# Scratch instructions added after semaphore waits in the attention and feed-forward blocks

A Trainium2 kernel in raw Bass, reviewed for correctness before it was run.

## The reference

~~~python
import numpy as np
import jax
import jax.numpy as jnp
def _softmax(x, axis=-1):
    return jax.nn.softmax(x, axis=axis)
def _gelu(x):
    return jax.nn.gelu(x, approximate=True)
def _silu(x):
    return jax.nn.silu(x)
def _sigmoid(x):
    return jax.nn.sigmoid(x)
def _layernorm(x, axis=-1, eps=1e-05):
    m = jnp.mean(x, axis=axis, keepdims=True)
    v = jnp.var(x, axis=axis, keepdims=True)
    return (x - m) / jnp.sqrt(v + eps)
def _scatter_add(tgt, idx, src, axis=0):
    return tgt.at[idx].add(src)
def _segment_sum(src, seg, n):
    return jax.ops.segment_sum(src, seg, n)
kernel_name = 'mk_seq_postln_d1_jaxref_r4_94e149'
def setup_inputs(seed: int=0):
    np.random.seed(seed)
    _w = jnp.asarray
    def _L0_attn_setup():
        import jax, jax.numpy as jnp
        import numpy as np
        EMBED_DIM = 256
        NUM_HEADS = 16
        def quat_norm(q, eps=1e-06):
            r, i, j, k = jnp.split(q, 4, axis=-1)
            n = jnp.sqrt(r * r + i * i + j * j + k * k + eps)
            return jnp.concatenate([r / n, i / n, j / n, k / n], axis=-1)
        def quat_linear(x, W, b):
            B, T, D = x.shape
            D4 = D // 4
            xs = x.reshape(B, T, 4, D4)
            A = jnp.einsum('btcd,wdo->btcwo', xs, W) + b
            r = A[:, :, 0, 0] - A[:, :, 1, 1] - A[:, :, 2, 2] - A[:, :, 3, 3]
            i = A[:, :, 1, 0] + A[:, :, 0, 1] + A[:, :, 3, 2] - A[:, :, 2, 3]
            j = A[:, :, 2, 0] - A[:, :, 3, 1] + A[:, :, 0, 2] + A[:, :, 1, 3]
            k = A[:, :, 3, 0] + A[:, :, 2, 1] - A[:, :, 1, 2] + A[:, :, 0, 3]
            return jnp.concatenate([r, i, j, k], axis=-1)
        key = jax.random.key(seed)
        ks = jax.random.split(key, 10)
        B, T, D = (2, 512, EMBED_DIM)
        D4 = D // 4
        s = 0.02
        x = jax.random.normal(ks[0], (B, T, D), dtype=jnp.float32)
        def proj(kw, kb):
            W = jax.random.normal(kw, (4, D4, D4), dtype=jnp.float32) * s
            b = jax.random.normal(kb, (4, D4), dtype=jnp.float32) * s
            return (W, b)
        qW, qb = proj(ks[1], ks[2])
        kW, kb = proj(ks[3], ks[4])
        vW, vb = proj(ks[5], ks[6])
        oW, ob = proj(ks[7], ks[8])
        J = jax.random.normal(ks[9], (D,), dtype=jnp.float32) * 0.01
        return {'x': x, 'qW': qW, 'qb': qb, 'kW': kW, 'kb': kb, 'vW': vW, 'vb': vb, 'oW': oW, 'ob': ob, 'J': J}
    _L0_attn_in = _L0_attn_setup()
    def _L0_ffn_setup():
        import jax, jax.numpy as jnp
        import numpy as np
        E = 16
        G = 4
        EPG = E // G
        K = 4
        TOPK_GROUP = 2
        PER_GROUP_K = K // TOPK_GROUP
        def _route(xf, router_w, correction_bias):
            S = xf.shape[0]
            logits = xf @ router_w.T
            scores = jax.nn.sigmoid(logits)
            sb = scores + correction_bias
            grp_top = jax.lax.top_k(sb.reshape(S, G, EPG), PER_GROUP_K)[0]
            group_scores = grp_top.sum(axis=-1)
            _, group_idx = jax.lax.top_k(group_scores, TOPK_GROUP)
            group_mask = jnp.zeros((S, G), sb.dtype).at[jnp.arange(S)[:, None], group_idx].set(1.0)
            score_mask = jnp.broadcast_to(group_mask[:, :, None], (S, G, EPG)).reshape(S, E)
            masked = jnp.where(score_mask > 0, sb, -jnp.inf)
            _, topk_idx = jax.lax.top_k(masked, K)
            w = jnp.take_along_axis(scores, topk_idx, axis=1)
            w = w / (w.sum(axis=-1, keepdims=True) + 1e-20)
            return (topk_idx, w, scores)
        key = jax.random.key(seed)
        ks = jax.random.split(key, 9)
        B, T, C, H, HS = (2, 256, 256, 64, 512)
        std = 0.02
        return {'x': jax.random.normal(ks[0], (B, T, C), jnp.float32), 'router_w': jax.random.normal(ks[1], (E, C), jnp.float32) * std, 'correction_bias': jnp.zeros((E,), jnp.float32), 'gate_w': jax.random.normal(ks[2], (E, C, H), jnp.float32) * std, 'up_w': jax.random.normal(ks[3], (E, C, H), jnp.float32) * std, 'down_w': jax.random.normal(ks[4], (E, H, C), jnp.float32) * std, 'shared_gate_w': jax.random.normal(ks[5], (HS, C), jnp.float32) * std, 'shared_up_w': jax.random.normal(ks[6], (HS, C), jnp.float32) * std, 'shared_down_w': jax.random.normal(ks[7], (C, HS), jnp.float32) * std}
    _L0_ffn_in = _L0_ffn_setup()
    _d = {'L0_attn_x': _L0_attn_in['x'], 'L0_attn_qW': _L0_attn_in['qW'], 'L0_attn_qb': _L0_attn_in['qb'], 'L0_attn_kW': _L0_attn_in['kW'], 'L0_attn_kb': _L0_attn_in['kb'], 'L0_attn_vW': _L0_attn_in['vW'], 'L0_attn_vb': _L0_attn_in['vb'], 'L0_attn_oW': _L0_attn_in['oW'], 'L0_attn_ob': _L0_attn_in['ob'], 'L0_attn_J': _L0_attn_in['J'], 'L0_ffn_router_w': _L0_ffn_in['router_w'], 'L0_ffn_correction_bias': _L0_ffn_in['correction_bias'], 'L0_ffn_gate_w': _L0_ffn_in['gate_w'], 'L0_ffn_up_w': _L0_ffn_in['up_w'], 'L0_ffn_down_w': _L0_ffn_in['down_w'], 'L0_ffn_shared_gate_w': _L0_ffn_in['shared_gate_w'], 'L0_ffn_shared_up_w': _L0_ffn_in['shared_up_w'], 'L0_ffn_shared_down_w': _L0_ffn_in['shared_down_w']}
    _x0 = _d['L0_attn_x']
    _d['L0_attn_x'] = jax.random.normal(jax.random.fold_in(jax.random.key(seed), 1), (16, 1024, 256), dtype=_x0.dtype)
    del _x0
    return _d
def reference(L0_attn_x, L0_attn_qW, L0_attn_qb, L0_attn_kW, L0_attn_kb, L0_attn_vW, L0_attn_vb, L0_attn_oW, L0_attn_ob, L0_attn_J, L0_ffn_router_w, L0_ffn_correction_bias, L0_ffn_gate_w, L0_ffn_up_w, L0_ffn_down_w, L0_ffn_shared_gate_w, L0_ffn_shared_up_w, L0_ffn_shared_down_w):
    def _L0_attn_ref(x, qW, qb, kW, kb, vW, vb, oW, ob, J):
        import jax, jax.numpy as jnp
        import numpy as np
        EMBED_DIM = 256
        NUM_HEADS = 16
        def quat_norm(q, eps=1e-06):
            r, i, j, k = jnp.split(q, 4, axis=-1)
            n = jnp.sqrt(r * r + i * i + j * j + k * k + eps)
            return jnp.concatenate([r / n, i / n, j / n, k / n], axis=-1)
        def quat_linear(x, W, b):
            B, T, D = x.shape
            D4 = D // 4
            xs = x.reshape(B, T, 4, D4)
            A = jnp.einsum('btcd,wdo->btcwo', xs, W) + b
            r = A[:, :, 0, 0] - A[:, :, 1, 1] - A[:, :, 2, 2] - A[:, :, 3, 3]
            i = A[:, :, 1, 0] + A[:, :, 0, 1] + A[:, :, 3, 2] - A[:, :, 2, 3]
            j = A[:, :, 2, 0] - A[:, :, 3, 1] + A[:, :, 0, 2] + A[:, :, 1, 3]
            k = A[:, :, 3, 0] + A[:, :, 2, 1] - A[:, :, 1, 2] + A[:, :, 0, 3]
            return jnp.concatenate([r, i, j, k], axis=-1)
        B, T, D = x.shape
        H = NUM_HEADS
        Dh = D // H
        scale = Dh ** (-0.5)
        q = quat_norm(quat_linear(x, qW, qb))
        k = quat_norm(quat_linear(x, kW, kb))
        v = quat_linear(x, vW, vb)
        q_ = q.reshape(B, T, H, Dh)
        k_ = k.reshape(B, T, H, Dh)
        v_ = v.reshape(B, T, H, Dh)
        scores = jnp.einsum('bthd,bshd->bhts', q_, k_) * scale
        scores = scores + jnp.mean(jnp.sin(J[:T])) * 0.1
        attn = jax.nn.softmax(scores, axis=-1)
        out = jnp.einsum('bhts,bshd->bthd', attn, v_).reshape(B, T, D)
        return quat_linear(out, oW, ob)
    def _L0_ffn_ref(x, router_w, correction_bias, gate_w, up_w, down_w, shared_gate_w, shared_up_w, shared_down_w):
        import jax, jax.numpy as jnp
        import numpy as np
        E = 16
        G = 4
        EPG = E // G
        K = 4
        TOPK_GROUP = 2
        PER_GROUP_K = K // TOPK_GROUP
        def _route(xf, router_w, correction_bias):
            S = xf.shape[0]
            logits = xf @ router_w.T
            scores = jax.nn.sigmoid(logits)
            sb = scores + correction_bias
            grp_top = jax.lax.top_k(sb.reshape(S, G, EPG), PER_GROUP_K)[0]
            group_scores = grp_top.sum(axis=-1)
            _, group_idx = jax.lax.top_k(group_scores, TOPK_GROUP)
            group_mask = jnp.zeros((S, G), sb.dtype).at[jnp.arange(S)[:, None], group_idx].set(1.0)
            score_mask = jnp.broadcast_to(group_mask[:, :, None], (S, G, EPG)).reshape(S, E)
            masked = jnp.where(score_mask > 0, sb, -jnp.inf)
            _, topk_idx = jax.lax.top_k(masked, K)
            w = jnp.take_along_axis(scores, topk_idx, axis=1)
            w = w / (w.sum(axis=-1, keepdims=True) + 1e-20)
            return (topk_idx, w, scores)
        B, T, C = x.shape
        S = B * T
        xf = x.reshape(S, C)
        sg = xf @ shared_gate_w.T
        su = xf @ shared_up_w.T
        shared_out = jax.nn.silu(sg) * su @ shared_down_w.T
        topk_idx, w, _scores = _route(xf, router_w, correction_bias)
        combine = jnp.zeros((S, E), xf.dtype).at[jnp.arange(S)[:, None], topk_idx].add(w)
        g = jnp.einsum('sc,ech->esh', xf, gate_w)
        u = jnp.einsum('sc,ech->esh', xf, up_w)
        h = jax.nn.silu(g) * u
        hw = h * combine.T[:, :, None]
        routed = jnp.einsum('esh,ehc->sc', hw, down_w)
        return (shared_out + routed).reshape(B, T, C)
    x = L0_attn_x
    x = _layernorm(x + _L0_attn_ref(x, L0_attn_qW, L0_attn_qb, L0_attn_kW, L0_attn_kb, L0_attn_vW, L0_attn_vb, L0_attn_oW, L0_attn_ob, L0_attn_J), axis=-1)
    x = _layernorm(x + _L0_ffn_ref(x, L0_ffn_router_w, L0_ffn_correction_bias, L0_ffn_gate_w, L0_ffn_up_w, L0_ffn_down_w, L0_ffn_shared_gate_w, L0_ffn_shared_up_w, L0_ffn_shared_down_w), axis=-1)
    return x
_drawn_inputs = setup_inputs
def setup_inputs(seed=0):
    import zlib
    import numpy as np
    out = dict(_drawn_inputs(seed))
    spreads = {'L0_ffn_correction_bias': (0.0, 0.8)}
    factors = {'L0_attn_qW': 8.0,
     'L0_attn_qb': 27.069,
     'L0_attn_kW': 8.0,
     'L0_attn_kb': 59.987,
     'L0_attn_vW': 8.0,
     'L0_attn_vb': 4.179,
     'L0_attn_oW': 4.023,
     'L0_ffn_router_w': 8.0,
     'L0_ffn_gate_w': 8.0,
     'L0_ffn_up_w': 8.0,
     'L0_ffn_down_w': 8.0,
     'L0_attn_J': 64.0,
     'L0_ffn_shared_gate_w': 7.5,
     'L0_ffn_shared_up_w': 7.475,
     'L0_ffn_shared_down_w': 7.505}
    for name, (base, spread) in spreads.items():
        noise = np.random.default_rng([zlib.crc32(name.encode()), seed]).standard_normal(out[name].shape)
        drawn = base * np.exp(spread * noise) if base else spread * noise
        out[name] = jnp.asarray(drawn.astype(out[name].dtype))
    for name, factor in factors.items():
        out[name] = (out[name] * factor).astype(out[name].dtype)
    return out
~~~

## The kernel before

This version passed the check below.

Parts that the change does not touch are left out, as marked.

~~~python
from contextlib import ExitStack
import concourse.bass as bass
import numpy as np
from concourse import mybir
ALU = mybir.AluOpType
ACT = mybir.ActivationFunctionType
F32 = mybir.dt.float32
F16 = mybir.dt.float16
BF16 = mybir.dt.bfloat16
AX = mybir.AxisListType.X
P = 128
B, T, D = 16, 1024, 256
HEADS, DH, COMP = 16, 16, 64
NHG = 4
ST = T // P
QS = 256.0
SIGN = {(1, 0): -1.0, (2, 0): -1.0, (3, 0): -1.0, (2, 1): -1.0, (3, 2): -1.0, (1, 3): -1.0}
NTOK = B * T
TB = 512
NTB = NTOK // TB
SUB = TB // P
E, EH, HS = 16, 64, 512
CR, CS = E * EH // P, HS // P
CH = CR + CS
RSQRT = ("x", "half", "y0", "u1", "v1", "y1", "u2", "v2", "y2", "u3", "v3", "y3")
def rsqrt(dve, V, S, rnd, last, y, x, u, eps, scale):
# ... lines 27 to 29 left out
    S.wait(dve, rnd, last)
    step(V.tensor_scalar(u, x, eps, scale, ALU.add, ALU.mult))
    S.wait(dve, rnd, "x")
    step(V.tensor_scalar(y.bitcast(I32), u.bitcast(I32), 1, None, ALU.logical_shift_right))
    S.wait(dve, rnd, "half")
    step(V.tensor_scalar(y.bitcast(I32), y.bitcast(I32), -1.0, float(0x5f3759df), ALU.mult, ALU.add))
    for n in (1, 2, 3):
        S.wait(dve, rnd, f"y{n - 1}")
        step(V.tensor_tensor(x, y, y, ALU.mult))
        S.wait(dve, rnd, f"u{n}")
        step(V.scalar_tensor_tensor(out=x, in0=x, scalar=-0.5, in1=u, op0=ALU.mult, op1=ALU.mult))
        S.wait(dve, rnd, f"v{n}")
        step(V.scalar_tensor_tensor(out=y, in0=x, scalar=1.5, in1=y, op0=ALU.add, op1=ALU.mult))
class Steps:
    def __init__(self, sem, names):
        self.sem, self.at, self.n = sem, {s: i + 1 for i, s in enumerate(names)}, len(names)
    def wait(self, eng, rnd, step):
        eng.wait_ge(self.sem, rnd * self.n + self.at[step])
def small_math(eng, nc, sem):
    count = [0]
    def link(ins):
        ins.then_inc(sem, 1)
        count[0] += 1
        eng.wait_ge(sem, count[0])
    return link, count
def attention(nc, x, qW, qb, kW, kb, vW, vb, oW, ob, J, x1):
    xrows = x.rearrange("b t d -> (b t) d")
    with ExitStack() as ctx:
        def sb(name, shape, dt=F32):
            return ctx.enter_context(nc.sbuf_tensor(name, shape, dt))
        def sem(name):
            return ctx.enter_context(nc.semaphore(name))
        kst = sb("k_stat", [P, 2, HEADS // 2, 2, T], F16)
        qmv = sb("q_mov", [P, 2, HEADS // 2, T], F16)
        vall = sb("v_all", [P, 2, ST, D])
        vstat = sb("v_stat", [P, ST, 4, 2, DH])
        prob = sb("prob", [P, 8, T])
        osb = sb("osb", [P, T])
        rden = sb("rden", [P, 2, 16])
        ot = sb("ot", [P, T])
        ysb = sb("y", [P, 2, ST, D])
        xt = sb("x_tile", [P, 2, D])
        xT = sb("xT", [P, 2, P])
        qkb = sb("qkb", [P, 2, 4, COMP])
        qkn = sb("qkn", [P, 2, 4, COMP])
        n2 = sb("n2", [P, 2, COMP])
        rn = sb("rn", [P, 2, COMP])
        nu = sb("nu", [P, 2, COMP])
        parts = sb("parts", [P, 2, HEADS, 4, DH], F16)
        wqkv = sb("wqkv", [P, 2, 3, D])
        wo = sb("wo", [P, NHG, D])
        bqkv = sb("bqkv", [P, 3, D])
        bo = sb("bo", [P, D])
        id32 = sb("id32", [P, P])
        id16 = sb("id16", [P, P], F16)
        jt = sb("jt", [P, 4])
        st6 = sb("st6", [P, ST, 6])
        mv = sb("mv", [P, ST, 2])
        rstd = sb("rstd", [P, ST])
        ru = sb("ru", [P, ST])
        base = prob[:, 0:3, :].rearrange("p a b -> p (a b)")
        wbase = base[:, 0:768].rearrange("p (m w o) -> p m w o", m=3, w=4)
        wobase = base[:, 768:1024].rearrange("p (w o) -> p w o", w=4)
        bbase = base[:, 1024:2048].rearrange("p (m w o) -> p m w o", m=4, w=4)
        jrow = base[:, 2048:2304]
        jk = base[:, 2304:2560]
        psS = ctx.enter_context(nc.psum_tensor("psS", [P, 2, T], F32))
        psO = ctx.enter_context(nc.psum_tensor("psO", [P, 2, 512], F32))
        pr0 = ctx.enter_context(nc.psum_tensor("pr0", [P, 512], F32))
        pr1 = ctx.enter_context(nc.psum_tensor("pr1", [P, 512], F32))
        pr0h = pr0[:].bitcast(F16)
        pr1h = pr1[:].bitcast(F16)
        w_loaded = sem("w_loaded")
        pool_setup = sem("pool_setup")
        dve_setup = sem("dve_setup")
        act_setup = sem("act_setup")
        x_loaded = [sem(f"x_loaded{k}") for k in range(2)]
        y_loaded = sem("y_loaded")
        y_biased = sem("y_biased")
        x1_stored = sem("x1_stored")
        scores_done = sem("scores_done")
        exp_done = sem("exp_done")
        pv_done = sem("pv_done")
        v_staged = sem("v_staged")
        proj_done = sem("proj_done")
        proj_added = sem("proj_added")
        PE_PREP = Steps(sem("pe_prep"), ["xT", "qk", "v", "qT", "kT"])
        DV_PREP = Steps(sem("dve_prep"), ["xT", "qk", "v", "n2", *RSQRT, "norm", "qhi", "khi0", "khi1", "qlo",
                                          "klo0", "klo1", "qT", "kT0", "kT1"])
        PL_PREP = Steps(sem("pool_prep"), ["sq"])
        DV_LN = Steps(sem("dve_ln"), [f"stats{s}" for s in range(ST)] + [f"mean{s}" for s in range(ST)] + [*RSQRT]
                      + [f"out{s}" for s in range(ST)])
        DV_NORM = Steps(sem("dve_norm"), ["o0", "o1", "r0", "m0", "r1", "m1", "n0", "n1"])
        NW = 6 + 4 + 4 + 1
        block = ctx.enter_context(nc.Block())
        def each_iteration(eng, prologue, body, tail, batch_end=lambda b, par: None):
            def batch(b, par, edge):
                body(b * 4, 0, b, par, edge)
                with eng.Fori(1, NHG) as hg:
                    body(b * 4 + hg, hg, b, par, edge)
                batch_end(b, par)
            prologue()
            batch(0, 0, "first")
            with eng.Fori(0, (B - 2) // 2) as b2:
                for odd in range(2):
                    batch(b2 * 2 + 1 + odd, 1 - odd, "")
            batch(B - 1, 1, "last")
            tail()
        def is_first(hg):
            return isinstance(hg, int)
        OGROUPS = [(1, 0, [(0, 1)], 0), (2, 0, [(1, 0), (2, 1)], 1), (2, 1, [(3, 0)], 1), (4, 0, [(4, 1)], 3),
                   (5, 0, [(5, 1)], 4), (6, 0, [(6, 0), (7, 1)], 5)]
        NOG = len(OGROUPS)
        @block.sync
        def _(sp):
# ... lines 145 to 155 left out
                sp.dma_start(xt[:, k, :], xrows[bass.ds(u * P, P), :]).then_inc(x_loaded[k], 16)
            def prologue():
                for k in range(2):
                    load_x(0, k, k, False)
                with sp.Fori(1, 4) as r:
                    for k in range(2):
                        load_x(r, k, r * 2 + k, True)
            def body(g, hg, b, par, edge):
                if edge != "last":
                    for k in range(2):
                        load_x(g + 4, k, (g + 4) * 2 + k, True)
                if is_first(hg):
                    if edge != "first":
                        sp.wait_ge(x1_stored, b * 16)
                    sp.dma_start(ysb[:, par], token_tiles(xrows, b)).then_inc(y_loaded, 16)
            def token_tiles(rows, b):
                return rows[bass.ds(b * T, T), :].rearrange("(s p) d -> p s d", p=P)
            def store(b, par):
                DV_LN.wait(sp, b, f"out{ST - 1}")
                sp.dma_start(token_tiles(x1, b), ysb[:, par]).then_inc(x1_stored, 16)
            def batch_end(b, par):
                if isinstance(b, int) and b == 0:
                    sp.sem_inc(x1_stored, 16)
                else:
                    store(b - 1, 1 - par)
            def tail():
                store(B - 1, 1)
                sp.wait_ge(x1_stored, 16 * (B + 1))
            each_iteration(sp, prologue, body, tail, batch_end)
        @block.gpsimd
        def _(pool):
            link, _c = small_math(pool, nc, pool_setup)
            link(nc.gpsimd.memset(id32[:], 0.0))
            link(nc.gpsimd.affine_select(out=id32[:], in_=id32[:], compare_op=ALU.not_equal, fill=1.0, base=0,
                                         pattern=[[-1, P]], channel_multiplier=1))
            link(nc.gpsimd.tensor_copy(id16[:], id32[:]))
            for par in range(2):
                link(nc.gpsimd.memset(kst[64:128, par, :, 0, :].bitcast(F32), 0.0))
                link(nc.gpsimd.memset(kst[0:64, par, :, 1, :].bitcast(F32), 0.0))
            assert _c[0] == POOL_SETUP
            pool.wait_ge(dve_setup, DVE_SETUP)
            def prep(u):
                DV_PREP.wait(pool, u, "qk")
                nc.gpsimd.tensor_tensor(qkn[:], qkb[:], qkb[:], ALU.mult).then_inc(PL_PREP.sem, 1)
            def stage_v(g, hg, par, s, first):
                if not first:
                    pool.wait_ge(pv_done, (g - 1) * 2 * ST + 2 * s + 2)
                src = vall[:, par, s, bass.ds(hg * COMP, COMP)].rearrange("p (j d) -> p j d", j=4)
                nc.gpsimd.tensor_copy(vstat[:, s, :, 0, :], src).then_inc(v_staged, 1)
            def prologue():
                with pool.Fori(0, 4) as r:
                    for k in range(2):
                        prep(r * 2 + k)
            def body(g, hg, b, par, edge):
                if is_first(hg):
                    DV_PREP.wait(pool, b * ST + ST - 1, "v")
                for s in range(ST):
                    stage_v(g, hg, par, s, is_first(hg) and edge == "first")
                if edge != "last":
                    prep((g + 4) * 2)
                    prep((g + 4) * 2 + 1)
                if is_first(hg):
                    pool.wait_ge(y_loaded, b * 16 + 16)
                    for s in range(ST):
                        nc.gpsimd.tensor_tensor(ysb[:, par, s], ysb[:, par, s], bo[:], ALU.add).then_inc(y_biased, 1)
            each_iteration(pool, prologue, body, lambda: None)
        @block.scalar
        def _(act):
            act.wait_ge(dve_setup, J_REDUCED)
            nc.scalar.activation(jk, jrow, ACT.Sin).then_inc(act_setup, 1)
            act.wait_ge(dve_setup, J_SUMMED)
            nc.scalar.activation(jt[:, 1:2], jt[:, 0:1], ACT.Exp, scale=0.1 / D).then_inc(act_setup, 1)
            def body(g, hg, b, par, edge):
                for n in range(4 * ST):
                    act.wait_ge(scores_done, g * 32 + n + 1)
                    if n % 4 == 0 and not (is_first(hg) and edge == "first" and n < 8):
                        act.wait_ge(pv_done, g * 2 * ST + (n // 4) * 2 - 2)
                    nc.scalar.activation(prob[:, n % 8, :], psS[:, n % 2, :], ACT.Exp,
                                         scale=DH ** -0.5 / (QS * QS)).then_inc(exp_done, 1)
            each_iteration(act, lambda: None, body, lambda: None)
        @block.vector
        def _(dve):
            V = nc.vector
            link, c = small_math(dve, nc, dve_setup)
            dve.wait_ge(w_loaded, 16 * NW)
            TWO_PI, MAGIC = float(2 * np.pi), 12582912.0
            link(V.tensor_scalar(jk, jrow, 1.0 / TWO_PI, MAGIC, ALU.mult, ALU.add))
            link(V.tensor_scalar(jk, jk, MAGIC, None, ALU.subtract))
            link(V.scalar_tensor_tensor(out=jrow, in0=jk, scalar=-6.28125, in1=jrow, op0=ALU.mult, op1=ALU.add))
            link(V.scalar_tensor_tensor(out=jrow, in0=jk, scalar=-(TWO_PI - 6.28125), in1=jrow, op0=ALU.mult, op1=ALU.add))
            link(V.tensor_scalar(jrow, jrow, 3.1415925, -3.1415925, ALU.min, ALU.max))
            assert c[0] == J_REDUCED
            dve.wait_ge(act_setup, 1)
            link(V.tensor_reduce(jt[:, 0:1], jk, AX, ALU.add))
            assert c[0] == J_SUMMED
            dve.wait_ge(act_setup, 2)
            ec = jt[:, 1:2]
            for i in range(4):
                rows = slice(64 * (i % 2), 64 * (i % 2) + 64)
                for o in range(4):
                    sgn = SIGN.get((i, o), 1.0)
                    cols = slice(o * COMP, o * COMP + COMP)
                    link(V.tensor_scalar(wqkv[rows, i // 2, :, cols], wbase[rows, :, o ^ i, :], sgn, None, ALU.mult))
                    if i == 0 and o == 0:
                        link(V.memset(wo[:], 0.0))
                    for j in range(4):
                        r = slice(32 * j, 32 * j + DH)
                        link(V.tensor_scalar(wo[r, i, cols], wobase[r, o ^ i, :], sgn, None, ALU.mult))
                    for dst, src in ((bqkv[:, :, cols], bbase[:, 0:3, o ^ i, :]), (bo[:, cols], bbase[:, 3, o ^ i, :])):
                        if i == 0:
                            link(V.tensor_copy(dst, src))
                        else:
                            link(V.tensor_tensor(dst, dst, src, ALU.add if sgn > 0 else ALU.subtract))
            link(V.tensor_scalar(bqkv[:, 2], bqkv[:, 2], ec, None, ALU.mult))
            link(V.memset(vstat[:], 1.0))
            link(V.tensor_scalar(vstat[:, :, :, 1, :].rearrange("p s j d -> p (s j) d"), vstat[:, :, :, 1, :].rearrange("p s j d -> p (s j) d"), ec, None, ALU.mult))
            assert c[0] == DVE_SETUP, c[0]
            dve.sem_inc(proj_added, 1)
            def step(S, ins):
                ins.then_inc(S.sem, 1)
            S = DV_PREP
# ... lines 277 to 286 left out
            def prep_v(u, par, s, g):
# ... lines 288 to 290 left out
                step(S, V.scalar_tensor_tensor(out=vall[:, par, s, :], in0=pr0[:, 0:256], scalar=ec, in1=bqkv[:, 2],
                                               op0=ALU.mult, op1=ALU.add))
            def prep_n(u):
                PL_PREP.wait(dve, u, "sq")
                step(S, V.tensor_reduce(n2[:], qkn[:].rearrange("p m c o -> p m o c"), AX, ALU.add))
            def prep_c(u):
                rsqrt(dve, V, S, u, "n2", rn[:], n2[:], nu[:], 1e-6, 1.0 / (QS * QS))
                S.wait(dve, u, RSQRT[-1])
                for_m = rn[:].unsqueeze(2).to_broadcast([P, 2, 4, COMP])
                step(S, V.tensor_tensor(qkn[:], qkb[:], for_m, ALU.mult))
                S.wait(dve, u, "norm")
                q, k = by_head(qkn, 0), by_head(qkn, 1)
                step(S, V.tensor_copy(hi_q, q.unsqueeze(2).to_broadcast([P, HEADS, 2, DH])))
                for t in (0, 2):
                    step(S, V.tensor_copy(parts[:, 1, :, t, :], k))
                S.wait(dve, u, "khi1")
                step(S, V.tensor_tensor(lo_q, q.unsqueeze(2).to_broadcast([P, HEADS, 2, DH]), hi_q, ALU.subtract))
                for t in (1, 3):
                    step(S, V.tensor_tensor(parts[:, 1, :, t, :], k, parts[:, 1, :, 0, :], ALU.subtract))
            def prep_d(u, par, s):
                tok = bass.ds(s * P, P)
                PE_PREP.wait(dve, u, "qT")
                step(S, V.tensor_copy(qmv[:, par, :, tok], pr1h.rearrange("p (a t) -> p a t", t=P)))
                PE_PREP.wait(dve, u, "kT")
                for e in range(2):
                    r = slice(64 * e, 64 * e + 64)
                    step(S, V.tensor_copy(kst[r, par, :, e, tok], pr0h[r].rearrange("p (a t) -> p a t", t=P)))
            def norm(g):
                N = DV_NORM
                for h in range(2):
                    dve.wait_ge(pv_done, g * 2 * ST + 2 * ST - 1 + h)
                    step(N, V.transpose(osb[:, 512 * h:512 * h + 512], psO[:, h, :]))
                for h in range(2):
                    blocks = osb[:, 512 * h:512 * h + 512].rearrange("p (b r) -> p b r", r=32)
                    N.wait(dve, g, f"o{h}")
                    step(N, V.reciprocal(rden[:, h], blocks[:, :, DH]))
                    N.wait(dve, g, f"r{h}")
                    step(N, V.tensor_tensor(blocks, blocks, rden[:, h].unsqueeze(2).to_broadcast([P, 16, 32]), ALU.mult))
                for h in range(2):
                    cols = slice(512 * h, 512 * h + 512)
                    N.wait(dve, g, f"m{h}")
                    step(N, V.transpose(ot[:, cols], osb[:, cols]))
            def add_proj(g, par, i):
                _, bank, items, _ = OGROUPS[i]
                dve.wait_ge(proj_done, g * NOG + i + 1)
                t0, c0 = items[0]
                n = len(items)
                src = (pr1 if bank else pr0)[:, 256 * c0:256 * (c0 + n)]
                dst = ysb[:, par, t0:t0 + n].rearrange("p s d -> p (s d)")
                V.tensor_tensor(dst, dst, src, ALU.add).then_inc(proj_added, 1)
            def ln(n, par):
                dve.wait_ge(proj_added, (n + 1) * NHG * NOG + 1)
                for s in range(ST):
                    step(DV_LN, V.bn_stats(st6[:, s, :], ysb[:, par, s, :]))
                DV_LN.wait(dve, n, f"stats{ST - 1}")
                for s in range(ST):
                    step(DV_LN, V.bn_aggr(mv[:, s, :], st6[:, s, :]))
                rsqrt(dve, V, DV_LN, n, f"mean{ST - 1}", rstd[:], mv[:, :, 1], ru[:], 1e-5, 1.0)
                DV_LN.wait(dve, n, RSQRT[-1])
                for s in range(ST):
                    step(DV_LN, V.tensor_scalar(ysb[:, par, s, :], ysb[:, par, s, :], mv[:, s, 0:1], rstd[:, s:s + 1],
                                                ALU.subtract, ALU.mult))
            def prologue():
                with dve.Fori(0, 4) as r:
                    for k in range(2):
                        u, s = r * 2 + k, r * 2 + k
                        prep_a(u)
                        prep_b(u)
                        prep_v(u, 0, s, None)
                        prep_n(u)
                        prep_c(u)
                        prep_d(u, 0, s)
            def body(g, hg, b, par, edge):
                po = 1 - par if is_first(hg) else par
                nxt = 1 - par
                prep, proj = edge != "last", not (is_first(hg) and edge == "first")
                if proj:
                    norm(g - 1)
                    if not is_first(hg):
                        dve.wait_ge(y_biased, b * ST + ST)
                for k in range(2):
                    u, s = (g + 4) * 2 + k, hg * 2 + k
                    if prep:
                        prep_a(u)
                    if k == 1 and proj:
                        add_proj(g - 1, po, 3)
                    if prep:
                        prep_b(u)
                        prep_v(u, nxt, s, None if edge == "first" else b * NHG * ST)
                    if proj:
                        add_proj(g - 1, po, 4 if k else 0)
                    if prep:
                        prep_n(u)
                    if proj:
                        add_proj(g - 1, po, 5 if k else 1)
                        if k == 0:
                            add_proj(g - 1, po, 2)
                    if prep:
                        prep_c(u)
                        prep_d(u, nxt, s)
                if is_first(hg) and proj:
                    ln(b - 1, po)
            def tail():
# ... lines 394 to 399 left out
        def _(pe):
            pe.wait_ge(dve_setup, DVE_SETUP)
            pe.wait_ge(pool_setup, POOL_SETUP)
            def transposes_x(u, k, r):
                pe.wait_ge(x_loaded[k], r * 16 + 16)
                for a in range(2):
                    mm = pe.transpose(pr0[:, P * a:P * a + P], xt[:, k, P * a:P * a + P], id32[:])
                mm.then_inc(PE_PREP.sem, 1)
            def project(u):
# ... lines 409 to 498 left out
J_REDUCED, J_SUMMED = 5, 6
DVE_SETUP = 6 + 16 * 7 + 1 + 3
POOL_SETUP = 3 + 4
def feed_forward(nc, x1, rw, cb, gw, uw, dw, sgw, suw, sdw, out):
    with ExitStack() as ctx:
        def sb(name, shape, dt=F32):
            return ctx.enter_context(nc.sbuf_tensor(name, shape, dt))
        def ps(name, shape):
            return ctx.enter_context(nc.psum_tensor(name, shape, F32))
        def sem(name):
            return ctx.enter_context(nc.semaphore(name))
        wg = sb("w_gate", [P, 2, CH, P])
        wu = sb("w_up", [P, 2, CH, P])
        wd = sb("w_down", [P, CH, D])
        wr = sb("w_router", [P, 2, E])
        sgl = sb("sg_load", [P, CS, D])
        sul = sb("su_load", [P, CS, D])
        sdl = sb("sd_load", [P, 2, HS])
        rl = sb("r_load", [P, D])
        cbias = sb("c_bias", [P, E])
        id32 = sb("id32b", [P, P])
        idb = sb("idb", [P, P], BF16)
        lower = sb("lower", [P, E, E])
        pick = sb("pick", [P, CR, P], BF16)
        xb = sb("xb", [P, 2, SUB, D])
        xT = sb("xTb", [P, 2, 2, TB])
        cT = sb("cT", [P, 2, TB], BF16)
        sig = sb("sig", [P, 2, TB])
        hid = sb("hid", [P, 2, TB])
        sc = sb("sc", [P, SUB, E])
        sbias = sb("sbias", [P, SUB, E])
        masked = sb("masked", [P, SUB, E])
        w = sb("w", [P, SUB, E])
        mx = sb("mx", [P, SUB * 4, 2])
        mn = sb("mn", [P, SUB * 4, 2])
        tp = sb("tp", [P, 4, SUB * 4])
        gsum = sb("gsum", [P, SUB, 4])
        gmask = sb("gmask", [P, SUB, 4])
        gpen = sb("gpen", [P, SUB, 4])
        cg = sb("cg", [P, 2, SUB, 4, 4])
        ce = sb("ce", [P, 2, SUB, E, E])
        wsum = sb("wsum", [P, SUB])
        comb = sb("comb", [P, SUB, P], BF16)
        y = sb("yb", [P, SUB, D])
        st6 = sb("st6b", [P, SUB, 6])
        mv = sb("mvb", [P, SUB, 2])
        rstd = sb("rstdb", [P, SUB])
        ru = sb("rub", [P, SUB])
        psG, psU, psD = ps("psG", [P, 2, TB]), ps("psU", [P, 2, TB]), ps("psD", [P, 2, TB])
        psC, psF = ps("psC", [P, TB]), ps("psF", [P, TB])
        psFh = psF[:].bitcast(BF16)
        w_loaded = sem("fw_loaded")
        pool_setup, pe_setup, dve_setup = sem("fpool_setup"), sem("fpe_setup"), sem("fdve_setup")
        x_loaded = [sem(f"fx_loaded{k}") for k in range(2)]
        stored = sem("stored")
        PE_F = Steps(sem("pe_front"), ["x0", "x1", "logits", "comb"])
        AC_F = Steps(sem("act_front"), ["x0", "x1", "sigmoid"])
        RSTEPS = ["sb", "mx", "mn", "top1", "t2a", "t2b", "top2", "gsum", "ggt", "geq", "gtie", "gall", "grank",
                  "gmask", "gpen", "m1", "masked", "egt", "eeq", "etie", "eall", "erank", "esel", "w", "ws", "wr", "rec",
                  "comb", "c1", "r1", "c2", "r2", "c3", "cT"]
        DV_F = Steps(sem("dve_front"), RSTEPS)
        PE_C = Steps(sem("pe_chunk"), [f"{n}{c}" for c in range(CH) for n in ("gate", "up", "comb")[:3 if c < CR else 2]])
        down_done = sem("down_done")
        sig_done = sem("sig_done")
        DV_C = Steps(sem("dve_chunk"), [f"{n}{c}" for c in range(CH) for n in ("g", "u", "h")[:3 if c < CR else 2]])
        DV_L = Steps(sem("dve_lnb"), ["y"] + [f"s{i}" for i in range(SUB)] + [f"a{i}" for i in range(SUB)] + [*RSQRT]
                     + [f"n{i}" for i in range(SUB)])
        NW = 4 + 1 + 3 + 1 + 1
        NS = 7
        block = ctx.enter_context(nc.Block())
        def tiles(eng, prologue, main, tail):
            prologue()
            main(0, 0, "first")
            with eng.Fori(0, (NTB - 2) // 2) as h:
                for odd in range(2):
                    main(h * 2 + 1 + odd, 1 - odd, "")
            main(NTB - 1, 1, "last")
            tail()
        def rows(a, i):
            return a[bass.ds(i * TB, TB), :].rearrange("(s p) d -> p s d", p=P)
        def step(S, ins):
            ins.then_inc(S.sem, 1)
        def last_of(c):
            return f"h{c}" if c < CR else f"u{c}"
        @block.sync
        def _(sp):
            def load(i, k):
                sp.dma_start(xb[:, k], rows(x1, i)).then_inc(x_loaded[k], 16)
            def prologue():
                load(0, 0)
                sp.dma_start(rl[0:E], rw).then_inc(w_loaded, 16)
                sp.dma_start(sgl[:], sgw.rearrange("(s p) d -> p s d", p=P)).then_inc(w_loaded, 16)
                sp.dma_start(sul[:], suw.rearrange("(s p) d -> p s d", p=P)).then_inc(w_loaded, 16)
                sp.dma_start(sdl[:], sdw.rearrange("(s p) d -> p s d", p=P)).then_inc(w_loaded, 16)
                sp.dma_start(cbias[:], cb.partition_broadcast(P)).then_inc(w_loaded, 16)
                for src, dst in ((gw, wg), (uw, wu)):
# ... lines 595 to 612 left out
            tiles(sp, prologue, main, tail)
        @block.gpsimd
        def _(pool):
            link, c = small_math(pool, nc, pool_setup)
            link(nc.gpsimd.memset(id32[:], 0.0))
            link(nc.gpsimd.affine_select(out=id32[:], in_=id32[:], compare_op=ALU.not_equal, fill=1.0, base=0,
                                         pattern=[[-1, P]], channel_multiplier=1))
            link(nc.gpsimd.tensor_copy(idb[:], id32[:]))
            link(nc.gpsimd.memset(lower[:], 1.0))
            link(nc.gpsimd.affine_select(out=lower[:], in_=lower[:], compare_op=ALU.is_gt, fill=0.0, base=0,
                                         pattern=[[1, E], [-1, E]], channel_multiplier=0))
            link(nc.gpsimd.memset(pick[:], 0.0))
            for part in range(3):
                v = pick[:].rearrange("p c (e h) -> p c e h", e=2)
                link(nc.gpsimd.affine_select(out=v, in_=v, compare_op=ALU.not_equal, fill=1.0, base=-E * part,
                                             pattern=[[-2, CR], [-1, 2], [0, EH]], channel_multiplier=1))
            link(nc.gpsimd.memset(comb[:], 0.0))
            assert c[0] == FPOOL_SETUP
        @block.scalar
# ... lines 632 to 654 left out
        def _(dve):
            V = nc.vector
# ... lines 657 to 667 left out
            def router_steps(i, k):
# ... lines 669 to 685 left out
                def s1():
                    other, own = gsum[:].unsqueeze(2).to_broadcast(four), gsum[:].unsqueeze(3).to_broadcast(four)
                    tt(i, "ggt", cg[:, 0], other, own, ALU.is_gt, "gsum")
                    tt(i, "geq", cg[:, 1], other, own, ALU.is_equal)
                    tt(i, "gtie", cg[:, 1], cg[:, 1], lower[:, 0:4, 0:4].unsqueeze(1).to_broadcast(four), ALU.mult, "geq")
                    tt(i, "gall", cg[:, 0], cg[:, 0], cg[:, 1], ALU.add, "gtie")
                    DV_F.wait(dve, i, "gall")
# ... lines 693 to 695 left out
                    DV_F.wait(dve, i, "gmask")
                    step(DV_F, V.tensor_scalar(gpen[:], gmask[:], 1.0, 1e30, ALU.subtract, ALU.mult))
                    tt(i, "m1", g3, sb3, gm3, ALU.mult, "gpen")
                    tt(i, "masked", g3, g3, gp3, ALU.add, "m1")
                def s2():
# ... lines 701 to 703 left out
                def s3():
                    tt(i, "etie", ce[:, 1], ce[:, 1], lower[:].unsqueeze(1).to_broadcast(full), ALU.mult, "eeq")
                    tt(i, "eall", ce[:, 0], ce[:, 0], ce[:, 1], ALU.add, "etie")
                def s4():
                    DV_F.wait(dve, i, "eall")
                    step(DV_F, V.tensor_reduce(w[:], ce[:, 0], AX, ALU.add))
                    DV_F.wait(dve, i, "erank")
                    step(DV_F, V.tensor_scalar(masked[:], w[:], 4.0, None, ALU.is_lt))
                    tt(i, "w", w[:], sc[:], masked[:], ALU.mult, "esel")
                    DV_F.wait(dve, i, "w")
                    step(DV_F, V.tensor_reduce(wsum[:], w[:], AX, ALU.add))
                    DV_F.wait(dve, i, "ws")
                    step(DV_F, V.tensor_scalar(wsum[:], wsum[:], 1e-20, None, ALU.add))
                def s5():
                    DV_F.wait(dve, i, "wr")
                    step(DV_F, V.reciprocal(wsum[:], wsum[:]))
                return s0, s1, s2, s3, s4, s5
            def combine(i, k):
                c1, c2, c3 = (comb[:, :, E * n:E * n + E] for n in range(3))
                tt(i, "comb", w[:], w[:], wsum[:].unsqueeze(2).to_broadcast([P, SUB, E]), ALU.mult, "rec")
                DV_F.wait(dve, i, "comb")
                step(DV_F, V.tensor_copy(c1, w[:]))
                tt(i, "r1", w[:], w[:], c1, ALU.subtract, "c1")
                DV_F.wait(dve, i, "r1")
                step(DV_F, V.tensor_copy(c2, w[:]))
                tt(i, "r2", w[:], w[:], c2, ALU.subtract, "c2")
                DV_F.wait(dve, i, "r2")
                step(DV_F, V.tensor_copy(c3, w[:]))
            def copy_comb(i, k):
                PE_F.wait(dve, i, "comb")
                step(DV_F, V.tensor_copy(cT[:, k, :], psFh[:, 0:TB]))
            def chunk(i, k, c, edge):
                dve.wait_ge(sig_done, i * CH + c + 1)
                step(DV_C, V.tensor_tensor(sig[:, c % 2], sig[:, c % 2], psG[:, c % 2], ALU.mult))
                PE_C.wait(dve, i, f"up{c}")
                if c >= 2 or edge != "first":
                    dve.wait_ge(down_done, i * CH + c - 1)
                DV_C.wait(dve, i, f"g{c}")
                step(DV_C, V.tensor_tensor(hid[:, c % 2], sig[:, c % 2], psU[:, c % 2], ALU.mult))
                if c < CR:
                    PE_C.wait(dve, i, f"comb{c}")
                    DV_C.wait(dve, i, f"u{c}")
                    step(DV_C, V.tensor_tensor(hid[:, c % 2], hid[:, c % 2], psC[:], ALU.mult))
            def residual(i, k):
                dve.wait_ge(down_done, i * CH + CH)
                dve.wait_ge(stored, i * 16 + 16)
                step(DV_L, V.tensor_tensor(y[:].rearrange("p s d -> p (s d)"), psD[:].rearrange("p a b -> p (a b)"),
                                           xb[:, k].rearrange("p s d -> p (s d)"), ALU.add))
            def norm_stats(i):
                DV_L.wait(dve, i, "y")
                for s in range(SUB):
                    step(DV_L, V.bn_stats(st6[:, s, :], y[:, s, :]))
                DV_L.wait(dve, i, f"s{SUB - 1}")
                for s in range(SUB):
                    step(DV_L, V.bn_aggr(mv[:, s, :], st6[:, s, :]))
            def norm_out(i):
                rsqrt(dve, V, DV_L, i, f"a{SUB - 1}", rstd[:], mv[:, :, 1], ru[:], 1e-5, 1.0)
                DV_L.wait(dve, i, RSQRT[-1])
                for s in range(SUB):
                    step(DV_L, V.tensor_scalar(y[:, s, :], y[:, s, :], mv[:, s, 0:1], rstd[:, s:s + 1],
                                               ALU.subtract, ALU.mult))
            def prologue():
                for s in router_steps(0, 0):
                    s()
                combine(0, 0)
                copy_comb(0, 0)
            def main(i, k, edge):
                steps = router_steps(i + 1, 1 - k)
                for c in range(CH):
                    chunk(i, k, c, edge)
                    if edge != "first":
                        if c == 0:
                            residual(i - 1, 1 - k)
                        if c == 1:
                            norm_stats(i - 1)
                        if c == 2:
                            norm_out(i - 1)
                    if edge != "last":
                        if c == 6:
                            steps[0]()
                            steps[1]()
                        if c == 7:
                            steps[2]()
                        if c == 8:
                            steps[3]()
                        if c == 9:
                            steps[4]()
                            steps[5]()
                            combine(i + 1, 1 - k)
                if edge != "last":
                    copy_comb(i + 1, 1 - k)
            def tail():
                residual(NTB - 1, 1)
                norm_stats(NTB - 1)
                norm_out(NTB - 1)
            tiles(dve, prologue, main, tail)
        @block.tensor
        def _(pe):
            pe.wait_ge(pool_setup, FPOOL_SETUP)
            pe.wait_ge(w_loaded, 16 * NW)
            for a in range(2):
                mm = pe.transpose(psC[:, E * a:E * a + E], rl[0:E, P * a:P * a + P], id32[0:E, 0:E])
            mm.then_inc(pe_setup, 1)
            for src, dst in ((sgl, psG), (sul, psU)):
                for a in range(2):
                    for s in range(CS):
                        mm = pe.transpose(dst[:, a, P * s:P * s + P], src[:, s, P * a:P * a + P], id32[:])
                    mm.then_inc(pe_setup, 1)
            for r in range(2):
                for s in range(CS):
                    mm = pe.transpose(psD[:, r, P * s:P * s + P], sdl[:, r, P * s:P * s + P], id32[:])
                mm.then_inc(pe_setup, 1)
            def front_x(i, k, a, load):
# ... lines 817 to 820 left out
                for s in range(SUB):
                    mm = pe.transpose(psF[:, P * s:P * s + P], xb[:, k, s, P * a:P * a + P], id32[:])
                step(PE_F, mm)
            def front_logits(i, k):
# ... lines 825 to 887 left out
FPOOL_SETUP = 10
_INS = ["L0_attn_x", "L0_attn_qW", "L0_attn_qb", "L0_attn_kW", "L0_attn_kb", "L0_attn_vW", "L0_attn_vb", "L0_attn_oW",
        "L0_attn_ob", "L0_attn_J", "L0_ffn_router_w", "L0_ffn_correction_bias", "L0_ffn_gate_w", "L0_ffn_up_w",
        "L0_ffn_down_w", "L0_ffn_shared_gate_w", "L0_ffn_shared_up_w", "L0_ffn_shared_down_w"]
def program(nc, ins, out):
    x, qW, qb, kW, kb, vW, vb, oW, ob, J, rw, cb, gw, uw, dw, sgw, suw, sdw = ins
    x1 = nc.dram_tensor("x1", (NTOK, D), F32, kind="Internal").ap()
    attention(nc, x, qW, qb, kW, kb, vW, vb, oW, ob, J, x1)
    feed_forward(nc, x1, rw, cb, gw, uw, dw, sgw, suw, sdw, out.rearrange("b t d -> (b t) d"))
def kernel(**inputs):
# ... lines 898 to 901 left out
    for name in _INS:
        a = np.ascontiguousarray(inputs[name])
        arrays[f"in_{name}"] = a
        ins.append(nc.dram_tensor(f"in_{name}", a.shape, mybir.dt.from_np(a.dtype), kind="ExternalInput").ap())
    out = nc.dram_tensor("out", (B, T, D), F32, kind="ExternalOutput").ap()
# ... lines 907 to 909 left out
~~~

## The change

The change adds a small independent instruction between a semaphore wait and the work that the wait guards. On VectorE a one-column `memset` separates the wait on `bn_stats` from the `bn_aggr` group, in both layer norms. On GpSimd a one-column multiply follows the `pv_done` wait, before `vstat` is overwritten. The results go to dedicated scratch tensors that nothing reads, so the computed values and the semaphore protocol should stay as they were.

~~~diff
--- before.py
+++ after.py
@@ -86,8 +86,10 @@
         st6 = sb("st6", [P, ST, 6])
         mv = sb("mv", [P, ST, 2])
         rstd = sb("rstd", [P, ST])
         ru = sb("ru", [P, ST])
+        spare = sb("spare", [P, 1])
+        pspare = sb("pspare", [P, 1])
         base = prob[:, 0:3, :].rearrange("p a b -> p (a b)")
         wbase = base[:, 0:768].rearrange("p (m w o) -> p m w o", m=3, w=4)
         wobase = base[:, 768:1024].rearrange("p (w o) -> p w o", w=4)
         bbase = base[:, 1024:2048].rearrange("p (m w o) -> p m w o", m=4, w=4)
@@ -199,8 +201,9 @@
                 nc.gpsimd.tensor_tensor(qkn[:], qkb[:], qkb[:], ALU.mult).then_inc(PL_PREP.sem, 1)
             def stage_v(g, hg, par, s, first):
                 if not first:
                     pool.wait_ge(pv_done, (g - 1) * 2 * ST + 2 * s + 2)
+                    nc.gpsimd.tensor_tensor(pspare[:], id32[:, 0:1], id32[:, 0:1], ALU.mult)
                 src = vall[:, par, s, bass.ds(hg * COMP, COMP)].rearrange("p (j d) -> p j d", j=4)
                 nc.gpsimd.tensor_copy(vstat[:, s, :, 0, :], src).then_inc(v_staged, 1)
             def prologue():
                 with pool.Fori(0, 4) as r:
@@ -342,8 +345,9 @@
                 dve.wait_ge(proj_added, (n + 1) * NHG * NOG + 1)
                 for s in range(ST):
                     step(DV_LN, V.bn_stats(st6[:, s, :], ysb[:, par, s, :]))
                 DV_LN.wait(dve, n, f"stats{ST - 1}")
+                V.memset(spare[:], 0.0)
                 for s in range(ST):
                     step(DV_LN, V.bn_aggr(mv[:, s, :], st6[:, s, :]))
                 rsqrt(dve, V, DV_LN, n, f"mean{ST - 1}", rstd[:], mv[:, :, 1], ru[:], 1e-5, 1.0)
                 DV_LN.wait(dve, n, RSQRT[-1])
@@ -543,8 +547,9 @@
         st6 = sb("st6b", [P, SUB, 6])
         mv = sb("mvb", [P, SUB, 2])
         rstd = sb("rstdb", [P, SUB])
         ru = sb("rub", [P, SUB])
+        spare = sb("spareb", [P, 1])
         psG, psU, psD = ps("psG", [P, 2, TB]), ps("psU", [P, 2, TB]), ps("psD", [P, 2, TB])
         psC, psF = ps("psC", [P, TB]), ps("psF", [P, TB])
         psFh = psF[:].bitcast(BF16)
         w_loaded = sem("fw_loaded")
@@ -753,8 +758,9 @@
                 DV_L.wait(dve, i, "y")
                 for s in range(SUB):
                     step(DV_L, V.bn_stats(st6[:, s, :], y[:, s, :]))
                 DV_L.wait(dve, i, f"s{SUB - 1}")
+                V.memset(spare[:], 0.0)
                 for s in range(SUB):
                     step(DV_L, V.bn_aggr(mv[:, s, :], st6[:, s, :]))
             def norm_out(i):
                 rsqrt(dve, V, DV_L, i, f"a{SUB - 1}", rstd[:], mv[:, :, 1], ru[:], 1e-5, 1.0)
~~~

## The check

The check is the build for the chip, then a run in the instruction-level simulator with its race detector on. The run must end, and the outputs must be finite and agree with the reference within bounds. The ways it can end:

A. it passes
B. a data race: two accesses to the same memory (SBUF, PSUM or DRAM) that nothing orders, a PSUM bank conflict among them
C. a semaphore race: a wait that different increments can meet, or an increment or clear that is not ordered with a wait and can change what the wait sees
D. deadlock or hang: instructions wait on each other for ever, whether the build finds the cycle, the simulator stops, or the run times out
E. NaN or inf turns up in an output or on the way
F. wrong values: finite, but they differ from the reference by more than the check allows
G. a read of memory that was never written or still holds another tile's data, or an access out of bounds
H. the build refuses the kernel: no space, an operand or instruction that the hardware rules do not allow, or a check of the builder such as low-precision accumulation
I. the chip stops the program with an error

## The review, before the run

**Pool scratch `pspare` (highest risk).** `stage_v` now issues `nc.gpsimd.tensor_tensor(pspare[:], id32[:, 0:1], id32[:, 0:1], ALU.mult)` with no increment. It runs for every `s` of every group except g = 0, which is 63 × 8 = 504 times, always on the same 4 bytes per partition.
- Within one group, the write at `s` and the write at `s+1` are separated only by `tensor_copy` and `pool.wait_ge(pv_done, (g - 1) * 2 * ST + 2 * s + 2)`.
- That wait is met by PE work of group g-1, so it says nothing about this group's earlier Pool instructions. Only program order on Pool orders the two writes.
- Both writes cover partitions 0–127 with the same pattern, so core k writes its own 16 partitions each time, in its own FIFO order. The Trainium skill's GPSIMD Engine Reference warns about an instruction reading partitions that a different core wrote. Here nothing reads `pspare`.
- A detector that demands a semaphore even for same-engine write-after-write would object. That is the main remaining doubt.

**`id32` as input.** Pool writes it in setup through `link`, which waits after each instruction. Nothing writes it later. Its first column is finite (1 in row 0, 0 elsewhere), and other engines only read it.

**VectorE `spare` in `ln`.** It is written once per batch, 16 times. After each memset, eight `bn_aggr` instructions increment `DV_LN`, and `rsqrt` waits for `mean7`. The next memset also sits behind `DV_LN.wait(dve, n, "stats7")`. The memset has no increment of its own, but VectorE is strict FIFO, so a later instruction's completion covers it.

**VectorE `spareb` in `norm_stats`.** It is written once per token tile, 32 times, and the waits on `a3` and on the next `s3` lie between writes. The argument is the same.

**Does the inserted instruction take the wait away from its consumer?** No. `wait_ge` stalls the engine's in-order stream.
- `bn_aggr` still starts only after all eight (or four) `bn_stats` increments.
- `tensor_copy` into `vstat` still starts only after PE has passed the matching `pv_done` count.

**Semaphore counts.** No new instruction increments anything.
- `DV_LN` keeps 8 + 8 + 12 + 8 = 36 steps per round, and `DV_L` keeps 1 + 4 + 4 + 12 + 4 = 25.
- `v_staged` keeps 8 per group.
- `POOL_SETUP` and `DVE_SETUP` count only `link` calls, so their asserts hold.
- No wait threshold moves, so no new cycle appears.

**SBUF space and aliasing.** Attention uses about 199.7 KiB per partition, including `kst` 64, `qmv` 32, `prob` 32, `vall` 16 and `ysb` 16. Two one-column tensors stay below about 208 KiB. They are allocated last among the SBUF tensors, so no earlier address moves. The feed-forward block needs roughly 93 KiB, so under stack allocation it does not reach attention's scratch. `spareb` falls on bytes that attention used, as its neighbours already do. It is first written in the second tile, long after the block boundary and several waits on PE.

**Operands.** All are fp32 `[P, 1]` starting at partition 0. Pool touches no PSUM. The multiply's two inputs start in the same quadrant, and the memsets have no inputs, so the VectorE cross-quadrant hang condition is not created.

**Uninitialised reads and numerics.** Both scratch tensors are written and never read. Every `bn_stats`, `bn_aggr`, `tensor_copy` and bias operand is unchanged, so the output is bitwise that of the earlier version.

**Least trust.** The place is the back-to-back `pspare` writes in `stage_v`, which rely on program order alone. Same-engine, same-pattern writes in a FIFO queue should count as ordered.

Chances: A 72, B 21, C 1, D 1, E 0, F 1, G 1, H 2, I 1.

Forecast: A.

## The result

The version failed with a data race.

~~~text
RaceCondition: Single-core race (core 0)
WRITE(pspare) without proper synchronization with prior op WRITE(pspare) which is Pool instruction #43, but this WRITE is only synchronized with Pool instructions through #33.
Prior Instruction I-456 :  PL TensorTensor wait:S[pv_done]>=R[Pool_tmp_453] out=[dt.float32@pspare_set:[[1, 128], [1, 1]]] in=[dt.float32@id32_set:[[128, 128], [1, 1]], dt.float32@id32_set:[[128, 128], [1, 1]]] op=AluOpType.mult 
Current Instruction I-467 :  PL TensorTensor wait:S[pv_done]>=R[Pool_tmp_464] out=[dt.float32@pspare_set:[[1, 128], [1, 1]]] in=[dt.float32@id32_set:[[128, 128], [1, 1]], dt.float32@id32_set:[[128, 128], [1, 1]]] op=AluOpType.mult 
~~~

## The repair

A later version passed the same check. Against the failing version:

~~~diff
--- before.py
+++ after.py
@@ -82,19 +82,19 @@
         bo = sb("bo", [P, D])
         id32 = sb("id32", [P, P])
         id16 = sb("id16", [P, P], F16)
         jt = sb("jt", [P, 4])
         st6 = sb("st6", [P, ST, 6])
         mv = sb("mv", [P, ST, 2])
         rstd = sb("rstd", [P, ST])
         ru = sb("ru", [P, ST])
         spare = sb("spare", [P, 1])
-        pspare = sb("pspare", [P, 1])
+        pspare = sb("pspare", [P, ST])
         base = prob[:, 0:3, :].rearrange("p a b -> p (a b)")
         wbase = base[:, 0:768].rearrange("p (m w o) -> p m w o", m=3, w=4)
         wobase = base[:, 768:1024].rearrange("p (w o) -> p w o", w=4)
         bbase = base[:, 1024:2048].rearrange("p (m w o) -> p m w o", m=4, w=4)
         jrow = base[:, 2048:2304]
         jk = base[:, 2304:2560]
         psS = ctx.enter_context(nc.psum_tensor("psS", [P, 2, T], F32))
         psO = ctx.enter_context(nc.psum_tensor("psO", [P, 2, 512], F32))
         pr0 = ctx.enter_context(nc.psum_tensor("pr0", [P, 512], F32))
@@ -196,19 +196,19 @@
                 link(nc.gpsimd.memset(kst[0:64, par, :, 1, :].bitcast(F32), 0.0))
             assert _c[0] == POOL_SETUP
             pool.wait_ge(dve_setup, DVE_SETUP)
             def prep(u):
                 DV_PREP.wait(pool, u, "qk")
                 nc.gpsimd.tensor_tensor(qkn[:], qkb[:], qkb[:], ALU.mult).then_inc(PL_PREP.sem, 1)
             def stage_v(g, hg, par, s, first):
                 if not first:
                     pool.wait_ge(pv_done, (g - 1) * 2 * ST + 2 * s + 2)
-                    nc.gpsimd.tensor_tensor(pspare[:], id32[:, 0:1], id32[:, 0:1], ALU.mult)
+                    nc.gpsimd.tensor_tensor(pspare[:, s:s + 1], id32[:, 0:1], id32[:, 0:1], ALU.mult)
                 src = vall[:, par, s, bass.ds(hg * COMP, COMP)].rearrange("p (j d) -> p j d", j=4)
                 nc.gpsimd.tensor_copy(vstat[:, s, :, 0, :], src).then_inc(v_staged, 1)
             def prologue():
                 with pool.Fori(0, 4) as r:
                     for k in range(2):
                         prep(r * 2 + k)
             def body(g, hg, b, par, edge):
                 if is_first(hg):
                     DV_PREP.wait(pool, b * ST + ST - 1, "v")
~~~

## Which parts matter

Each of these was run through the same check:

- only the part of the repair at lines 91 to 91 (from `pspare = sb("pspare", [P, 1])`) of the failing version: was refused by the build ("AssertionError: tensor_tensor free size mismatch: AP[0] has 8 elements per partition, AP[1] has 1 elements per partition /   line 134, in each_iteration: batch(0, 0, "first") /   line 131, in batch: body(b * 4 + hg, hg, b, par, edge)")
- only the part of the repair at lines 205 to 205 (from `nc.gpsimd.tensor_tensor(pspare[:], id32[:, 0:1], id32[:, 0:1], ALU.mul`) of the failing version: was refused by the build ("IndexError: slice (Some(1), Some(2), None) for dimension 1 is out of range [0, 1] for [128, 1] /   line 134, in each_iteration: batch(0, 0, "first") /   line 131, in batch: body(b * 4 + hg, hg, b, par, edge)")

## Why

**The fault.** The new line in `stage_v`, `nc.gpsimd.tensor_tensor(pspare[:], id32[:, 0:1], id32[:, 0:1], ALU.mult)`, always writes the same column of a one-column tensor. It carries no `then_inc`. `body` calls `stage_v` for every `s` in `range(ST)`, so in each group after g = 0 Pool writes `pspare` eight times.

Between the write at `s` and the write at `s+1` stand two things:
- the `tensor_copy` into `vstat`, which increments `v_staged`; Pool waits on nothing that follows from that increment before the next write;
- the wait `pool.wait_ge(pv_done, (g - 1) * 2 * ST + 2 * s + 2)`, which increments for group g-1 satisfy.

For g = 1 the thresholds are 2, 4, ..., 16, all reached by group 0. Meeting them says nothing about a multiply that Pool issued earlier in group 1. Only Pool's program order relates the two writes, and the detector does not accept that as completion.

The message fits. Both instructions are `PL TensorTensor`, both wait on `pv_done`, and both write `pspare`. The later one "is only synchronized with Pool instructions through #33", while the earlier write is #43. Some ordering is known at that point, but only up to an older Pool instruction.

**The repair.** It has two lines, which together give each `s` its own column: `pspare = sb("pspare", [P, ST])` and the output `pspare[:, s:s + 1]`. The eight writes of one group no longer overlap.

Column `s` is written again only in the next group. There the wait is for `pv_done` at g·16 + 2s + 2, which is group g's own use of step `s`. If PE takes that step after the matching `v_staged` increment, as the protocol implies, the chain runs multiply, copy, PE, `pv_done`, next multiply. The PE lines are left out, but the passing run supports this.

Each line was also run alone and refused by the build. With only the wider tensor, the output has 8 elements against 1. With only the slice, columns 1:2 lie outside `[128, 1]`. Those runs show that the two lines need each other; neither tests the race by itself.

This is a cure of the ordering, not a silencing: overlapping unordered writes became disjoint, and the remaining reuse lies behind a cross-engine chain. The values were never at stake, since nothing reads `pspare`.

**Not involved.** Both `V.memset` lines on `spare` stay unchanged in the passing version. Their rewrites lie behind waits on steps that come after the previous memset, for example `DV_LN.wait(dve, n, RSQRT[-1])`.

**Not settled.** Which `s` the two instructions belong to is open. Counting compute instructions alone gives 7 + 8 + 8 + 2 + 8 = 33 Pool instructions before the first multiply, so that multiply would be #34 counted from one, or #33 counted from zero. The tool's #43 therefore counts something more or belongs to another step. Through which chain #33 became known is not shown either.

## On a chip

Harm to the output is not to be expected: nothing reads `pspare`, and every write stores the same value, the square of `id32`'s first column. The Trainium skill's GPSIMD Engine Reference says consecutive Pool instructions are not a barrier between the cores, but the stale case it describes is a read of partitions that another core wrote, and here each core only rewrites its own 16 partitions. This rests on that page and the code; no chip run is shown.

## The review in hindsight

The review found the right place. It named `pspare` as the highest risk, saw that the `pv_done` wait "says nothing about this group's earlier Pool instructions", and wrote "Only program order on Pool orders the two writes." It then chose A with B at 21.

The step that went wrong is "Same-engine, same-pattern writes in a FIFO queue should count as ordered." That assumes the detector credits issue order on one engine as completion. The review argued from what Pool's cores would do and from the lack of a reader, but the check asks for a wait or an explicit drain between these two overlapping writes.

The kernel itself showed the stricter convention. The `link` of `small_math` follows each setup instruction passed to it with `eng.wait_ge(sem, count[0])`, and `rsqrt` places `S.wait(dve, rnd, "x")` and its kin between dependent VectorE instructions. Even `prep`, which rewrites all of `qkn`, waits for `qk` of its own round first. The new multiply was an overlapping rewrite with no such wait.

The VectorE part was sound: it looked for waits between successive memsets and found them, and those lines passed unchanged in the repaired version.

## What to carry to other kernels

In a hand-synchronised kernel, treat a scratch write on VectorE, ScalarE or GpSimd like any other write: for each pair of overlapping writes, even on one of these engines and even if nothing reads them, find the wait or the explicit drain that proves the first finished. A wait in between counts only if the increment that meets it comes after the earlier write; here it came from the previous group. If a loop rewrites a scratch column too early, one column per step can push the reuse out to a distance that an existing wait covers.
